# A change to a kernel

A Trainium2 kernel in raw Bass. Each change is traced through the code before it is run; then its result is given, and at the end why.

## The inputs

The reference program's inputs, by name, type and shape:

~~~text
x: float32 [50000, 128]
src: int32 [25000]
dst: int32 [25000]
edge_attr_128: float32 [25000, 128]
edge_type_8: int32 [25000]
edge_weight: float32 [25000]
L0_gnn_w1a: float32 [128, 64]
L0_gnn_b1a: float32 [64]
L0_gnn_w1b: float32 [64, 64]
L0_gnn_b1b: float32 [64]
L0_gnn_w2a: float32 [64, 256]
L0_gnn_b2a: float32 [256]
L0_gnn_w2b: float32 [256, 256]
L0_gnn_b2b: float32 [256]
L0_gnn_wl: float32 [256, 128]
L0_gnn_bl: float32 [128]
L1_gnn_bases: float32 [4, 128, 128]
L1_gnn_w_comp: float32 [8, 4]
L2_gnn_W: float32 [128, 128]
L2_gnn_bias: float32 [128]
L3_gnn_W: float32 [3, 128, 128]
L3_gnn_att_src: float32 [3, 128]
L3_gnn_att_dst: float32 [3, 128]
L3_gnn_W_e: float32 [3, 128, 128]
L3_gnn_att_edge: float32 [3, 128]
L3_gnn_bias: float32 [3, 128]
L3_gnn_ln_gamma: float32 [3, 128]
L3_gnn_ln_beta: float32 [3, 128]
~~~

## The kernel

This version passes the check below. Parts that the changes do not touch are left out, as marked.

~~~python
from contextlib import ExitStack
import numpy as np
import concourse.bass as bass
from concourse import mybir
F32 = mybir.dt.float32
I32 = mybir.dt.int32
BF16 = mybir.dt.bfloat16
ALU = mybir.AluOpType
ACT = mybir.ActivationFunctionType
AXX = mybir.AxisListType.X
N = 50000
E = 25000
D = 128
H = 64
CE = 127
G4 = 4
ROWP = 100
CHUNKS = 2 * ROWP
AG = CHUNKS // G4
SLOTS = 128 * CHUNKS
GN = 128 * G4
DG = -(-N // GN)
NPAD = DG * GN
# ... lines 24 to 30 stand in the diff
    full = (count - 1) // UN
    for i in range(UN * first):
        step(i // UN, i % UN)
    with eng.Fori(first, full) as k:
        for u in range(UN):
            step(k, u)
    for i in range(full * UN, count + lag):
        step(i // UN, i % UN)
def live(k, u, lag, count):
    return not isinstance(k, int) or 0 <= UN * k + u - lag < count
def wait(eng, sem, value):
    if not isinstance(value, int) or value > 0:
        eng.wait_ge(sem, value)
class Chain:
    def __init__(self, eng, sem, per):
        self.eng, self.sem, self.per, self.j = eng, sem, per, per
# ... lines 47 to 53 left out
    def last(self, hold=None):
        if hold:
            hold(self.eng, (self.sem, self.n * self.per + self.j))
# ... lines 57 to 61 left out
class Net:
# ... lines 63 to 65 left out
    def scope(self, phase):
        ctx = ExitStack()
        nc = self.nc
        def sb(name, shape, dt=F32):
            return ctx.enter_context(nc.sbuf_tensor(f"{phase}_{name}", shape, dt))
# ... lines 71 to 73 left out
        def sem(name):
            sems.append(nc.alloc_semaphore(name=f"{phase}_{name}"))
            return sems[-1]
# ... lines 77 to 84 left out
        def sb(n, shape, dt=F32):
            return mem.enter_context(nc.sbuf_tensor(f"{name}_{n}", shape, dt))
# ... lines 87 to 89 left out
    def allocate(self, ctx):
        nc = self.nc
        self.begun = ctx.enter_context(nc.semaphore("begun"))
        def sb(name, shape, dt=F32):
            return ctx.enter_context(nc.sbuf_tensor(name, shape, dt))
        def dram(name, rows, width, dt=F32):
            return nc.dram_tensor(name, (rows, width), dt, kind="Internal").ap()
        self.ident = sb("ident", [128, 128])
        self.iota = sb("iota", [128, 128])
        self.msgs = sb("msgs", [128, CHUNKS, XW])
        self.slot_id = sb("slot_id", [128, CHUNKS], I32)
        self.q = sb("q", [128, CHUNKS])
        self.src_i = sb("src_i", [128, CHUNKS], I32)
        self.dst_i = sb("dst_i", [128, CHUNKS], I32)
        self.own_i = sb("own_i", [128, CHUNKS], I32)
# ... lines 105 to 110 stand in the diff
        self.dis = sb("dis", [128, CHUNKS])
        self.att_s = sb("att_s", [128, CHUNKS, 3])
        self.w_edge = sb("w_edge", [128, CHUNKS])
        self.w_self = sb("w_self", [128, CHUNKS])
# ... lines 115 to 137 left out
        self.t2 = dram("t_h1", SLOTS + NPAD, H)
        self.t3 = dram("t_x1", SLOTS + NPAD, D)
        self.t4 = dram("t_x2", SLOTS + 128, D)
        self.th = [dram(f"t_gat{l}", SLOTS + NPAD, XW) for l in range(3)]
        self.x3 = dram("t_x3", SLOTS + NPAD, D)
# ... lines 143 to 149 stand in the diff
        for sem, value in waits:
            wait(eng, sem, value)
    def slots(self, t, k, u, lag=0):
        v = t[0:SLOTS, :].rearrange("(p c) f -> p c f", p=128)
        return v[:, bass.ds((UN * k + u - lag) * G4, G4), :]
    def nodes(self, t, k, u, lag=0, base=SLOTS):
        v = t[base:base + NPAD, :].rearrange("(g p j) f -> g p j f", p=128, j=G4)
        return v[bass.ds(UN * k + u - lag, 1), :, :, :].rearrange("g p j f -> p (g j) f")
    def weights_parts(self, sb, ps, sem):
# ... lines 159 to 166 left out
        loaded, ready, folded, turned, kept, made = (
            sem("w_loaded"), sem("ready"), sem("folded"), sem("w_turned"), sem("kept"), sem("made"))
        zeroed, stored, centred, columns = sem("zeroed"), sem("stored"), sem("centred"), sem("columns")
# ... lines 170 to 197 left out
        def store(sp):
            sp.wait_ge(zeroed, 1)
            sp.dma_start(self.t4[SLOTS:SLOTS + 128, :], spread[:, 3, :]).then_inc(stored, 16)
            sp.wait_ge(loaded, 16 * len(loads))
            sp.wait_ge(stored, 16)
        def fill(pool):
# ... lines 204 to 206 left out
            nc.gpsimd.memset(spread[:, 3, :], 0.0).then_inc(zeroed, 1)
            nc.gpsimd.memset(begin[:], 0.0).then_inc(self.begun, 1)
            pool.wait_ge(ready, 3)
            nc.gpsimd.affine_select(out=self.ident[:], in_=self.ident[:], compare_op=ALU.not_equal,
                                    fill=1.0, base=0, pattern=[[-1, 128]],
                                    channel_multiplier=1).then_inc(ready, 1)
            nc.gpsimd.iota(self.iota[:], pattern=[[1, 128]], base=0, channel_multiplier=0,
                           allow_small_or_imprecise_dtypes=True).then_inc(ready, 1)
        def fold(dve):
# ... lines 216 to 228 left out
            for n, c in enumerate((b2b[:, 0:1], b2b[:, 1:2], bcol[:, 0:1], bcol[:, 1:2])):
                if n == 3:
                    dve.wait_ge(stored, 16)
# ... lines 232 to 269 left out
        def turn(pe):
# ... lines 271 to 276 left out
            nc.tensor.transpose(p_x[:, 3 * D:4 * D], wgr[:], self.ident[:]).then_inc(turned, 1)
# ... lines 278 to 294 left out
    def segments_parts(self, sb, ps, sem):
# ... lines 296 to 305 left out
        deg_tmp = sb("nodes", [128, NPAD // 128], I32)
# ... lines 307 to 309 left out
        loaded, cleared, told, v, turned, rows_done, gone = (
            sem("loaded"), sem("cleared"), sem("told"), sem("v"), sem("turned"), sem("rows_done"), sem("gone"))
# ... lines 312 to 324 left out
        def load(sp):
            sp.wait_ge(cleared, 4)
            for dst, src in dst_loads + other_loads:
                sp.dma_start(dst, src).then_inc(loaded, 16)
# ... lines 329 to 342 stand in the diff
            nc.gpsimd.memset(raw[:].rearrange("p a b -> p (a b)"), 0).then_inc(cleared, 1)
            nc.gpsimd.memset(wr[:], 0.0).then_inc(cleared, 1)
            nc.gpsimd.memset(row[:].rearrange("p a b -> p (a b)"), 0.0).then_inc(cleared, 1)
        def tell(pool):
            nc.gpsimd.iota(halves(pos[:]), pattern=[[0, 2], [1, 128]], base=0, channel_multiplier=0,
                           allow_small_or_imprecise_dtypes=True).then_inc(told, 1)
            nc.gpsimd.iota(deg_tmp[:], pattern=[[1, NPAD // 128]], base=SLOTS,
                           channel_multiplier=NPAD // 128).then_inc(told, 1)
# ... lines 351 to 356 stand in the diff
        def find(dve):
            count = [0]
            def after(ins):
                count[0] += 1
# ... lines 361 to 367 stand in the diff
            at = lambda t: halves(t[:])[:, :, 1:128]
            nc.vector.tensor_tensor(at(start), cur, halves(dstf[:, 0:RE]), ALU.not_equal).then_inc(v, 1)
            nc.vector.tensor_tensor(at(self.end), cur, halves(dstf[:, 2:RE + 2]), ALU.not_equal).then_inc(v, 1)
            nc.vector.tensor_copy(halves(row[:, 0])[:, :, 1:128], halves(raw[:, 0])).then_inc(v, 1)
            nc.vector.tensor_scalar(halves(row[:, 1])[:, :, 1:128], cur, float(N - 1), None, ALU.min).then_inc(v, 1)
            nc.vector.tensor_copy(halves(row[:, 3])[:, :, 1:128], halves(wr[:])).then_inc(v, 1)
            nc.vector.tensor_copy(halves(row[:, 4])[:, :, 1:128], halves(raw[:, 1])).then_inc(v, 1)
            count[0] += 6
            dve.wait_ge(v, count[0])
            nc.vector.tensor_scalar(self.notend[:], self.end[:], -1.0, 1.0, ALU.mult, ALU.add).then_inc(v, 1)
            nc.vector.tensor_scalar(self.startneg[:], start[:], -BIG, None, ALU.mult).then_inc(v, 1)
            nc.vector.tensor_scalar(halves(row[:, 2])[:, :, 1:128], cur, float(-FAR), None, ALU.add).then_inc(v, 1)
            nc.vector.tensor_tensor(tmp[:], self.end[:], pos[:], ALU.mult).then_inc(v, 1)
            count[0] += 4
            dve.wait_ge(v, count[0])
# ... lines 383 to 403 left out
            dve.wait_ge(turned, 1)
            both = lambda t: t.rearrange("q (p j) -> q j p", j=2)
            of = lambda n: p[n][:, 0:CHUNKS].rearrange("q (j p) -> q j p", j=2)
            nc.vector.tensor_copy(both(self.src_i[:]), of(0)).then_inc(v, 1)
            nc.vector.tensor_copy(both(self.dst_i[:]), of(1)).then_inc(v, 1)
            nc.vector.tensor_copy(both(self.own_i[:]), of(2)).then_inc(v, 1)
            nc.vector.tensor_copy(both(wcol[:]), of(3)).then_inc(v, 1)
            nc.vector.tensor_copy(both(ty[:]), of(4)).then_inc(v, 1)
            nc.vector.tensor_copy(both(self.q[:]), of(5)).then_inc(v, 1)
            nc.vector.tensor_copy(self.flag_rows[:].rearrange("o a b -> o (a b)"), p[6][0:1, 0:2 * ROWP]).then_inc(v, 1)
# ... lines 414 to 420 stand in the diff
            for n in range(6):
                for j in range(2):
                    nc.tensor.transpose(p[n][:, j * ROWP:(j + 1) * ROWP], row[:, n, j * 128:(j + 1) * 128], idp)
            nc.tensor.transpose(p[6][0:1, 0:ROWP], self.preneg[:, 255:256], idp)
            nc.tensor.transpose(p[6][0:1, ROWP:2 * ROWP], self.open[:, 0:1], idp).then_inc(turned, 1)
# ... lines 426 to 428 left out
        ctx, sb, ps, sem = self.scope("st")
# ... lines 430 to 456 left out
    def gather_group(self, pool, k, u, count, idx, stage, staged, table, ring, width, arrived, freed, **bound):
        nc = self.nc
        def put(k, u):
            if not isinstance(k, int) or k > 0:
                pool.wait_ge(arrived[u], 16 * G4 * k)
            i = UN * k + u
            nc.gpsimd.tensor_copy(stage[:, u, :], idx[:, bass.ds(i * G4, G4)]).then_inc(staged, 1)
# ... lines 464 to 466 left out
        if not isinstance(i, int) or i + 1 < count:
            put(k + (u + 1) // UN, (u + 1) % UN)
        self.hold(pool, (staged, i + 1), *freed(k, u))
        for j in range(G4):
            nc.gpsimd.indirect_dma_start(
                out=ring[:, u, j, 0:width], out_offset=None, in_=table,
                in_offset=bass.IndirectOffsetOnAxis(ap=stage[:, u, j:j + 1], axis=0), **bound).then_inc(arrived[u], 16)
    def resident_gather(self, idx, table, width, arrived, chunks=range(CHUNKS), **bound):
        for c in chunks:
# ... lines 476 to 520 stand in the diff
        if part == 0:
            for j in range(G4):
                last = nc.vector.bn_stats(out=st[:, j, :], in_=rows(j))
            chain.put(last)
        elif part == 1:
            chain.last(self.hold)
# ... lines 527 to 538 left out
    def norm_apply(self, out, rows, rs, nb, tiles=range(G4)):
        for j in tiles:
            last = self.nc.scalar.activation(out[:, j, :], rows[:, j, :], ACT.Identity,
                                             bias=nb[:, j:j + 1], scale=rs[:, j:j + 1])
# ... lines 543 to 549 stand in the diff
            x = sb("x", [128, UN, G4, D])
            xt = sb("xt", [D, GN]); ha = sb("ha", [D, GN // 2]); ht = sb("ht", [D, GN // 2]); hh = sb("hh", [D, 2, 2, GN])
            h1 = sb("h1", [128, 2, G4, H])
            r = sb("r", [128, 2, G4, D]); x1 = sb("x1", [128, 2, G4, D]); v = sb("v", [128, 2, G4, D])
            x3 = sb("x3", [128, 2, G4, D]); x3t = sb("x3t", [D, GN]); h0 = sb("h0", [128, 2, G4, XW])
# ... lines 555 to 561 left out
            arrived = [sem(f"arrived{u}") for u in range(UN)]
            out2, out3, outx, outh = ([sem(f"{n}{u}") for u in range(2)] for n in ("out2_", "out3_", "outx_", "outh_"))
            names = ("pe_xt", "act_xt", "pe_a", "act_a", "pe_b", "act_b", "pe_h1", "dve_h1", "pe_c", "act_c",
                     "pe_o", "dve_r", "dve_inv", "act_rs", "dve_nb", "act_x1", "dve_v", "dve_inv2", "act_rs2",
                     "dve_nb2", "act_x3", "pe_x3t", "act_x3t", "pe_h0", "dve_h0", "link1", "link2", "cleared")
            s = {n: sem(n) for n in names}
            last_rows = (N - (DG - 1) * GN) // G4
            @block.sync
            def _(sp):
                sp.wait_ge(s["cleared"], 1)
                def step(k, u):
                    i = UN * k + u
                    if live(k, u, 0, DG):
                        wait(sp, s["dve_r"], i - UN + 1)
                        if isinstance(i, int) and i == DG - 1:
                            sp.dma_start(x[0:last_rows, u], a["x"][(DG - 1) * GN:N, :].rearrange("(p j) f -> p j f", j=G4)).then_inc(arrived[u], 16)
                        else:
                            t = a["x"][0:(DG - 1) * GN, :].rearrange("(g p j) f -> g p j f", p=128, j=G4)
                            sp.dma_start(x[:, u], t[bass.ds(i, 1)].rearrange("g p j f -> p (g j) f")).then_inc(arrived[u], 16)
                    for lag, done, table, rows, sems in ((2, "dve_h1", self.t2, h1, out2), (5, "act_x1", self.t3, x1, out3),
                                                         (7, "act_x3", self.x3, x3, outx), (9, "dve_h0", self.th[0], h0, outh)):
                        if live(k, u, lag, DG):
                            w = (u - lag) % 2
                            sp.wait_ge(s[done], i - lag + 1)
                            sp.dma_start(self.nodes(table, k, u, lag), rows[:, w]).then_inc(sems[w], 16)
                steps(sp, DG, 9, step, 3)
                for o in (out2, out3, outx, outh):
                    self.all_stored(sp, o, DG)
# ... lines 590 to 597 stand in the diff
                    i = UN * k + u
                    def folded(tiles):
                        if live(k, u, 2, DG):
                            if tiles[0] == 0:
                                pe.wait_ge(s["act_c"], i - 1)
                                wait(pe, s["dve_r"], i - 2)
# ... lines 604 to 617 left out
                    if live(k, u, 1, DG):
                        self.hold(pe, (s["act_a"], i), (s["dve_h1"], i - 1))
                        nc.tensor.matmul(p_b[:, 0:256], self.w1b2[:], ha[:], start=True, stop=True).then_inc(s["pe_b"], 1)
                    if live(k, u, 0, DG):
                        pe.wait_ge(arrived[u], 16 * (k + 1))
# ... lines 623 to 633 left out
                    if live(k, u, 0, DG):
                        pe.wait_ge(s["act_xt"], i + 1)
                        wait(pe, s["act_a"], i)
                        for b in range(2):
                            m = nc.tensor.matmul(p_a[b * H:(b + 1) * H, 0:256], self.w1a[:], xt[:, b * 256:(b + 1) * 256], start=True, stop=True)
                        m.then_inc(s["pe_a"], 1)
# ... lines 640 to 652 left out
            def _(act):
                def step(k, u):
# ... lines 655 to 663 left out
                    if live(k, u, 1, DG):
                        act.wait_ge(s["pe_b"], i)
                        wait(act, s["pe_c"], i - 1)
                        wait(act, s["pe_h1"], i - 1)
                        nc.scalar.activation(ht[:], p_b[:, 0:256], ACT.Relu, bias=self.b1b2[:]).then_inc(s["act_b"], 1)
                    if live(k, u, 0, DG):
                        act.wait_ge(s["pe_xt"], i + 1)
                        wait(act, s["pe_a"], i)
# ... lines 672 to 704 left out
            def _(dve):
                link1 = Chain(dve, s["link1"], 7)
                link2 = Chain(dve, s["link2"], 3)
                def step(k, u):
# ... lines 709 to 735 left out
                    if live(k, u, 3, DG):
# ... lines 737 to 739 left out
                        nc.vector.tensor_tensor(r[:, w3 % 2].rearrange("p a b -> p (a b)"), p_o[:],
                                                x[:, w3].rearrange("p a b -> p (a b)"), ALU.add).then_inc(s["dve_r"], 1)
                    rows_out(0)
                    if live(k, u, 3, DG):
                        dve.wait_ge(s["dve_r"], i - 2)
# ... lines 745 to 776 left out
    def select_group(self, m, k, u, lag, weight=None, tiles=range(G4)):
# ... lines 778 to 795 left out
    def ring_gather(self, nc, pool, sb, sem, idx, table, width, ring, arrived, freeing, per, count=AG, **bound):
# ... lines 797 to 803 left out
    def stored(self, eng, sems, k, u, lag):
        n = UN * k + u - lag
        if len(sems) == UN:
            if not isinstance(n, int):
                eng.wait_ge(sems[(u - lag) % UN], 16 * (k + (u - lag) // UN))
            elif n >= UN:
                eng.wait_ge(sems[n % UN], 16 * (n // UN))
        elif not isinstance(n, int):
            eng.wait_ge(sems[(u - lag) % 2], 16 * (2 * k + (u - lag) // 2))
        elif n >= 2:
            eng.wait_ge(sems[n % 2], 16 * (n // 2))
    def stored_rows(self, eng, sem, times):
        wait(eng, sem, 16 * G4 * times)
    def all_stored(self, eng, sems, count):
        for w, sem in enumerate(sems):
            eng.wait_ge(sem, 16 * ((count + len(sems) - 1 - w) // len(sems)))
    def hidden(self, g):
        t = self.msgs[0:H].rearrange("p (g c) f -> p g (c f)", c=G4)
# ... lines 822 to 835 stand in the diff
            rows = sb("rows", [128, UN + 1, G4, D]); tr = sb("tr", [D, 2, GN]); et_c = sb("et_c", [128, CHUNKS, 3])
            pick = sb("pick", [128, 8, CHUNKS])
            tmp = pick[:, 0:3]; e4, sums = (xd[0:ROWP, 2 * n:2 * n + 2].rearrange("p a b c -> p (a b c)").rearrange("p (n k) -> p n k", n=4) for n in range(2))
# ... lines 839 to 865 stand in the diff
                        wait(sp, s["pe_e"], i - UN + 1)
                        if isinstance(i, int) and i == 0:
                            sp.wait_ge(s["blank"], 2)
                            sp.dma_start(rows[1:128, 0, 0, :], attr[0:CE, :]).then_inc(s["first_e"], 16)
                            sp.dma_start(rows[:, 0, 1:G4, :], bass.AP(tensor=attr.tensor, offset=(CE - 1) * D,
                                                                      ap=[[D, 128], [CE * D, G4 - 1], [1, D]])).then_inc(arrivede[0], 16)
                        elif isinstance(i, int) and i == AG - 1:
                            sp.dma_start(rows[0:tail + 1, UN, 0, :], attr[i * G4 * CE - 1:E, :]).then_inc(s["last_e"], 16)
                        else:
                            v = bass.AP(tensor=attr.tensor, offset=(G4 * CE - 1) * D,
                                        ap=[[G4 * CE * D, AG - 2], [D, 128], [CE * D, G4], [1, D]])
                            sp.dma_start(rows[:, u], v[bass.ds(i - 1, 1)].rearrange("g p j f -> p (g j) f")).then_inc(arrivede[u], 16)
                    if live(k, u, 3, AG):
                        w = (u - 3) % 2
                        sp.wait_ge(s["dve_b"], i - 2)
                        sp.dma_start(self.slots(self.xd, k, u, 3), xb[:, w]).then_inc(outb[w], 16)
                    if live(k, u, 6, AG):
                        w = u % 2
                        sp.wait_ge(s["dve_h"], i - 5)
                        sp.dma_start(self.slots(self.t2, k, u, 6), h1[:, w]).then_inc(out2[w], 16)
                steps(sp, AG, 6, step, 2)
                self.all_stored(sp, out2, AG)
                self.all_stored(sp, outb, AG)
# ... lines 889 to 895 stand in the diff
                    times = 16 * (k + (0 if u < 1 else 1))
                    if live(k, u, 1, AG):
                        wait(pe, s["dve_s"], i - 2)
                        for j in range(G4):
                            t = nc.tensor.transpose(p_t[:, w, j * D:(j + 1) * D], msg((i - 1) * G4 + j), self.ident[:])
                        t.then_inc(s["pe_t"], 1)
                    if live(k, u, 3, AG):
                        pe.wait_ge(s["dve_r"], i - 2)
# ... lines 904 to 910 stand in the diff
                        t.then_inc(s["pe_x"], 1)
                        wait(pe, s["act_e"], i - 1)
                        if isinstance(i, int) and i == AG:
                            pe.wait_ge(s["last_e"], 16)
                            g = UN
                        else:
                            if isinstance(i, int) and i == 1:
                                pe.wait_ge(s["first_e"], 16)
                            pe.wait_ge(arrivede[v], times)
# ... lines 920 to 922 left out
                        t.then_inc(s["pe_e"], 1)
                    if live(k, u, 4, AG):
                        pe.wait_ge(s["act_a"], i - 3)
                        wait(pe, s["act_b"], i - 4)
                        nc.tensor.matmul(p_b[0:H, :], self.w1b[:], ha[:], start=True, stop=True).then_inc(s["pe_b"], 1)
                    if live(k, u, 2, AG):
                        pe.wait_ge(s["act_e"], i - 1)
                        wait(pe, s["dve_e"], i - 2)
                        for j in range(G4):
                            t = nc.tensor.matmul(p_r[:, 3 * j:3 * j + 3], tr[:, u % 2, j * D:(j + 1) * D], self.ve[:], start=True, stop=True)
                        t.then_inc(s["pe_r"], 1)
                    if live(k, u, 5, AG):
                        pe.wait_ge(s["act_b"], i - 4)
# ... lines 936 to 938 left out
                        t.then_inc(s["pe_h"], 1)
                for i in range(AG + 5):
                    step(i // UN, i % UN)
                pe.wait_ge(s["dve_e"], AG)
# ... lines 943 to 953 left out
                pe.wait_ge(s["runs"], 1)
                for n in range(4):
                    t = nc.tensor.matmul(p_b[0:ROWP, n:n + 1], run4[0:1, n, 0:ROWP], one[:], start=True, stop=True)
                t.then_inc(s["pe_in"], 1)
                pe.wait_ge(s["fixed"], 1)
# ... lines 959 to 962 left out
                t.then_inc(s["pe_cols"], 1)
            @block.scalar
            def _(act):
                def step(k, u):
                    i = UN * k + u
                    if live(k, u, 1, AG):
                        act.wait_ge(s["pe_e"], i)
                        wait(act, s["pe_r"], i - 2)
                        nc.scalar.activation(tr[:, (u - 1) % 2], p_e[:], ACT.Copy).then_inc(s["act_e"], 1)
                    if live(k, u, 3, AG):
                        act.wait_ge(s["pe_a"], i - 2)
                        wait(act, s["pe_b"], i - 3)
                        nc.scalar.activation(ha[:], p_a[0:H, :], ACT.Relu, bias=self.b1a[:]).then_inc(s["act_a"], 1)
                    if live(k, u, 4, AG):
                        act.wait_ge(s["pe_b"], i - 3)
                        nc.scalar.activation(self.hidden(i - 4), p_b[0:H, :], ACT.Relu, bias=self.b1b[:]).then_inc(s["act_b"], 1)
# ... lines 979 to 982 left out
            def _(dve):
                count = [0]
                def after(ins):
                    count[0] += 1
                    ins.then_inc(s["mix"], 1)
                    dve.wait_ge(s["mix"], count[0])
                nc.vector.memset(rows[:, 0, 0, :], 0.0).then_inc(s["blank"], 1)
                nc.vector.memset(rows[:, UN].rearrange("p b c -> p (b c)"), 0.0).then_inc(s["blank"], 1)
                for r in range(8):
                    nc.vector.tensor_scalar(pick[:, r], self.ty[:], float(r), None, ALU.is_equal).then_inc(s["mix"], 1)
                nc.vector.memset(one[:], 1.0).then_inc(s["mix"], 1)
                nc.vector.memset(run4[:], 0.0).then_inc(s["mix"], 1)
                count[0] += 10
                dve.wait_ge(s["mix"], count[0])
# ... lines 997 to 1002 left out
                def step(k, u):
                    i = UN * k + u
                    if live(k, u, 2, AG):
                        dve.wait_ge(s["pe_x"], i - 1)
                        dve.wait_ge(s["dve_s"], i - 1)
                        wait(dve, s["pe_a"], i - 3)
                        nc.vector.tensor_tensor(rt[:, u % 2], p_x[:], at[:, u % 2], ALU.add).then_inc(s["dve_r"], 1)
                    if live(k, u, 1, AG):
                        v, w = (u - 1) % UN, (u - 1) % 2
                        dve.wait_ge(s["pe_t"], i)
                        dve.wait_ge(arrivedf[v], 16 * (k + (0 if u < 1 else 1)))
                        wait(dve, s["dve_r"], i - 2)
                        if isinstance(i, int) and i == 1:
                            first = 0.0
                        else:
                            self.hold(dve, (s["dve_s"], i - 1))
# ... lines 1019 to 1025 stand in the diff
                        dve.wait_ge(s["pe_r"], i - 1)
                        nc.vector.tensor_copy(et_c[:, bass.ds((i - 2) * G4, G4), :],
                                              p_r[:, 0:3 * G4].rearrange("p (c l) -> p c l", l=3)).then_inc(s["dve_e"], 1)
                    if live(k, u, 5, AG):
                        w = (u - 5) % 2
                        dve.wait_ge(s["pe_h"], i - 4)
                        self.stored(dve, out2, k, u, 5)
# ... lines 1033 to 1039 left out
                dve.wait_ge(s["mix"], count[0])
# ... lines 1041 to 1050 left out
                last.then_inc(s["runs"], 1)
                dve.wait_ge(s["pe_in"], 1)
# ... lines 1053 to 1056 left out
                last.then_inc(s["fixed"], 1)
                dve.wait_ge(s["pe_cols"], 1)
                for n in range(4):
                    nc.vector.tensor_copy(self.deg[:, :, n].rearrange("q (p j) -> q j p", j=2),
                                          p_t[:, n // 2, (n % 2) * 256:(n % 2) * 256 + CHUNKS].rearrange("q (j p) -> q j p", j=2)).then_inc(s["mix"], 1)
                count[0] += 4
                dve.wait_ge(s["mix"], count[0])
# ... lines 1064 to 1068 left out
                dve.wait_ge(s["fin"], 3)
                for l in range(3):
                    nc.vector.tensor_tensor(self.deg[:, :, 1 + l], self.deg[:, :, 1 + l], tmp[:, 1, :], ALU.mult).then_inc(s["fin"], 1)
# ... lines 1072 to 1077 stand in the diff
        ctx, sb, ps, sem = self.scope("dg")
# ... lines 1079 to 1087 stand in the diff
        with ctx:
            ring = sb("ring", [128, UN, G4, H]); xd = sb("xd", [128, UN, G4, D]); fl = sb("fl", [128, UN, GN], BF16)
            at = sb("at", [H, 2, GN]); rt = sb("rt", [H, 2, GN])
            hh = sb("hh", [D, 2, 2, GN]); y = sb("y", [128, UN, G4, D]); x1 = sb("x1", [128, 2, G4, D])
# ... lines 1092 to 1098 left out
            out3 = [sem(f"out3_{u}") for u in range(2)]
# ... lines 1100 to 1104 left out
            def _(pool):
                self.ring_gather(nc, pool, sb, sem, self.row_i, self.t2, H, ring, garr, s["pe_t"], 1)
            @block.sync
            def _(sp):
                def step(k, u):
                    i = UN * k + u
                    if live(k, u, 0, AG):
                        wait(sp, s["dve_s"], i - UN + 1)
                        f = self.flags[bass.ds(i * GN, GN)].rearrange("(o n) -> o n", o=1).to_broadcast([128, GN])
                        sp.dma_start(fl[:, u], f).then_inc(arrivedf[u], 16)
                    if live(k, u, 3, AG):
                        w = (u - 3) % UN
                        wait(sp, s["dve_y"], i - 3 - UN + 1)
                        sp.dma_start(xd[:, w], self.slots(self.xd, k, u, 3)).then_inc(arrivedx[w], 16)
                    if live(k, u, 8, AG):
                        w = u % 2
                        sp.wait_ge(s["act_x1"], i - 7)
                        sp.dma_start(self.slots(self.t3, k, u, 8), x1[:, w]).then_inc(out3[w], 16)
# ... lines 1123 to 1125 left out
            def _(pe):
                def step(k, u):
# ... lines 1128 to 1138 left out
                    def first(t):
                        if live(k, u, 3, AG):
                            if t == 0:
                                pe.wait_ge(s["dve_r"], i - 2)
# ... lines 1143 to 1145 left out
                    if live(k, u, 1, AG):
# ... lines 1147 to 1150 left out
                        t.then_inc(s["pe_t"], 1)
# ... lines 1152 to 1216 left out
                        nc.vector.tensor_tensor_scan(at[:, w], fl[0:H, f], p_t[0:H, w], start, ALU.mult, ALU.add).then_inc(s["dve_s"], 1)
# ... lines 1218 to 1220 left out
                        nc.vector.tensor_tensor(rt[:, u % 2], self.hidden(i - 2), at[:, u % 2], ALU.add).then_inc(s["dve_r"], 1)
# ... lines 1222 to 1230 left out
    def phase_rgcn(self):
        nc = self.nc
        ctx, sb, ps, sem = self.scope("rg")
        with ctx:
            ring = sb("ring", [128, UN, G4, D]); x1 = sb("x1", [128, UN, G4, D])
# ... lines 1236 to 1241 left out
            arrived = [sem(f"arrived{u}") for u in range(UN)]
            outx = [sem(f"outx_{u}") for u in range(UN)]; outz = [sem(f"outz_{u}") for u in range(2)]
# ... lines 1244 to 1248 left out
            def _(pool):
                stage = sb("g_stage", [128, UN, G4], I32)
                staged = sem("g_staged")
                def step(k, u):
# ... lines 1253 to 1256 left out
                    if live(k, u, 8, AG):
# ... lines 1258 to 1260 left out
                        else:
                            times = n // 2 if isinstance(n, int) else 2 * k + (u - 8) // 2
# ... lines 1263 to 1437 left out
    def gat_rows_out(self, rows, p_h, inv=None, half=(0, 1)):
# ... lines 1439 to 1445 left out
    def gat_att(self, rows, p_h, group, half=(0, 1)):
# ... lines 1447 to 1450 left out
    def phase_gcn(self):
        nc = self.nc
        ctx, sb, ps, sem = self.scope("gc")
        with ctx:
            ring = sb("ring", [128, UN, G4, D]); x2 = sb("x2", [128, UN, G4, D]); fl = sb("fl", [128, UN, GN], BF16)
# ... lines 1456 to 1460 left out
            arrived = [sem(f"arrived{u}") for u in range(UN)]
            arrivedf = [sem(f"arrivedf{u}") for u in range(UN)]
            outx = [sem(f"outx_{u}") for u in range(UN)]; outh = [sem(f"outh_{u}") for u in range(2)]
# ... lines 1464 to 1469 left out
                self.ring_gather(nc, pool, sb, sem, self.row4_i, self.t4, D, ring, garr, s["pe_t"], 1)
# ... lines 1471 to 1563 left out
                        nc.vector.tensor_tensor(x2[:, w], x2[:, w], self.each(self.bg[:]), ALU.add).then_inc(s["dve_b"], 1)
# ... lines 1565 to 1584 left out
                        nc.vector.tensor_tensor_scan(at[:, w], fl[:, f], p_t[:, w], start, ALU.mult, ALU.add).then_inc(s["dve_s"], 1)
# ... lines 1586 to 1596 left out
    def phase_gat_nodes(self, layer):
        nc = self.nc
        last_layer = layer == 2
        ctx, sb, ps, sem = self.scope(f"n{layer}")
        with ctx:
# ... lines 1602 to 1604 left out
            arrived = [sem(f"arrived{u}") for u in range(UN)]
            outs = [sem(f"outs{u}") for u in range(UN)]
            got = sem("got")
# ... lines 1608 to 1745 left out
    def phase_gat_weights(self, layer):
        nc = self.nc
        ctx, sb, ps, sem = self.scope(f"s{layer}")
        with ctx:
# ... lines 1750 to 1801 left out
            def _(dve):
                count = [0]
                def after(ins):
                    count[0] += 1
                    ins.then_inc(v, 1)
                    dve.wait_ge(v, count[0])
# ... lines 1808 to 1886 left out
    def phase_gat_sums(self, layer):
        nc = self.nc
        last_layer = layer == 2
        ctx, sb, ps, sem = self.scope(f"a{layer}")
        with ctx:
# ... lines 1892 to 1895 left out
            arrived = [sem(f"arrived{u}") for u in range(UN)]
# ... lines 1897 to 1934 left out
            if last_layer:
                @block.gpsimd
                def _(pool):
                    def step(k, u):
                        i = UN * k + u
                        if live(k, u, 8, AG):
# ... lines 1941 to 1944 left out
                            for j in range(G4):
                                nc.gpsimd.indirect_dma_start(
                                    out=self.out, out_offset=bass.IndirectOffsetOnAxis(ap=stage[:, u, j:j + 1], axis=0),
                                    in_=res[:, u, j, :], in_offset=None, bounds_check=N - 1,
                                    oob_is_err=False).then_inc(outs[u], 16)
# ... lines 1950 to 2032 left out
                        nc.vector.tensor_tensor_scan(tt[:, v], fl[:, v], p_t[:, v % 2], first, ALU.mult, ALU.add).then_inc(s["dve_s"], 1)
# ... lines 2034 to 2104 left out
~~~

## The check

Each version is built for the chip and then run in the instruction-level simulator with its race detector on. The run must end, and the outputs must be finite and agree with the reference within bounds. A version can fail by a data race, a semaphore race, a deadlock, NaN or inf, wrong values, a read of memory that it has not written, or a refusal by the build. The simulator fills memory that was never written with NaN and refuses most reads of bytes that still belong to an earlier tile.

## Change 1, to the kernel above

~~~diff
--- before.py
+++ after.py
@@ -24,7 +24,7 @@
 XW = D + 4
 RE = 2 * CE
 EPS = 1e-5
-FAR = 65535
+FAR = 1 << 17
 BIG = 1e30
 UN = 4
 def steps(eng, count, lag, step, first=1):
@@ -105,6 +105,7 @@
         self.row_i = sb("row_i", [128, CHUNKS], I32)
         self.row4_i = sb("row4_i", [128, CHUNKS], I32)
         self.zero_id = sb("zero_id", [128, CHUNKS], I32)
+        self.put_i = sb("put_i", [128, CHUNKS], I32)
         self.ty = sb("ty", [128, CHUNKS]); self.wcol = sb("wcol", [128, CHUNKS]); self.wcomp = sb("wcomp", [128, 8, 4])
         self.coef = sb("coef", [128, 4, CHUNKS])
         self.deg = sb("deg", [128, CHUNKS, 4])
@@ -143,7 +144,7 @@
         self.xd = dram("t_xd", SLOTS, D)
         self.x2 = dram("t_x2s", SLOTS, D)
         self.flags = nc.dram_tensor("t_flags", (SLOTS,), BF16, kind="Internal").ap()
-        self.where = dram("t_where", NPAD, 1, I32)
+        self.where = dram("t_where", NPAD + SLOTS, 1, I32)
     def hold(self, eng, *waits):
         waits = [(sem, v if isinstance(v, int) else eng.to_reg(v)) for sem, v in waits]
         eng.wait_ge(self.begun, 1)
@@ -329,14 +330,11 @@
             sp.dma_start(wcomp[:], a["L1_gnn_w_comp"].rearrange("(o r) b -> o r b", o=1).to_broadcast([128, 8, 4])).then_inc(loaded, 16)
         def store(sp, zeroes):
             sp.wait_ge(told, 2)
-            sp.dma_start(self.where.rearrange("(p t) o -> p (t o)", p=128), deg_tmp[:]).then_inc(gone, 16)
+            sp.dma_start(self.where[0:NPAD].rearrange("(p t) o -> p (t o)", p=128), deg_tmp[:]).then_inc(gone, 16)
             sp.wait_ge(zeroes, 16)
-            for n in range(2):
-                sp.dma_start(self.msgs[0:1, n * ROWP:(n + 1) * ROWP, 0:D],
-                             self.t4[SLOTS:SLOTS + ROWP, :].rearrange("(o c) f -> o c f", o=1)).then_inc(gone, 16)
             sp.wait_ge(flagged, 1)
             sp.dma_start(self.flags.rearrange("(p k) -> p k", p=ROWP), goes16[:]).then_inc(gone, 16)
-            sp.wait_ge(gone, 64)
+            sp.wait_ge(gone, 32)
             sp.wait_ge(loaded, 16 * n_loads)
         def clear(pool):
             nc.gpsimd.memset(dst_raw[:], FAR).then_inc(cleared, 1)
@@ -351,6 +349,8 @@
             nc.gpsimd.iota(self.slot_id[:], pattern=[[1, CHUNKS]], base=0,
                            channel_multiplier=CHUNKS).then_inc(told, 1)
             nc.gpsimd.iota(self.zero_id[:], pattern=[[0, CHUNKS]], base=SLOTS, channel_multiplier=1).then_inc(told, 1)
+            nc.gpsimd.iota(self.put_i[:], pattern=[[1, CHUNKS]], base=NPAD,
+                           channel_multiplier=CHUNKS).then_inc(told, 1)
             nc.gpsimd.memset(self.end[:], 0.0).then_inc(told, 1)
             nc.gpsimd.memset(start[:], 0.0).then_inc(told, 1)
             nc.gpsimd.memset(self.startneg[:], 0.0).then_inc(told, 1)
@@ -361,7 +361,7 @@
                 ins.then_inc(v, 1)
                 dve.wait_ge(v, count[0])
             dve.wait_ge(loaded, 16 * n_loads)
-            dve.wait_ge(told, 7)
+            dve.wait_ge(told, 8)
             after(nc.vector.tensor_copy(dstf[:], dst_raw[:]))
             after(nc.vector.memset(dstf[0:1, 0:1], -1.0))
             cur = halves(dstf[:, 1:RE + 1])
@@ -414,7 +414,10 @@
             count[0] += 7
             dve.wait_ge(v, count[0])
             after(nc.vector.tensor_scalar(self.flag_goes[:], self.flag_rows[:, 0, :], -1.0, None, ALU.is_gt))
-            after(nc.vector.memset(self.src_i[0:1, :], FAR))
+            nc.vector.memset(self.src_i[0:1, :], 0).then_inc(v, 1)
+            nc.vector.tensor_tensor(self.put_i[:], self.own_i[:], self.put_i[:], ALU.min).then_inc(v, 1)
+            count[0] += 2
+            dve.wait_ge(v, count[0])
         def turn(pe):
             pe.wait_ge(rows_done, 1)
             idp = self.ident[0:ROWP, 0:ROWP]
@@ -476,45 +479,41 @@
             self.nc.gpsimd.indirect_dma_start(
                 out=self.msgs[:, c, 0:width], out_offset=None, in_=table,
                 in_offset=bass.IndirectOffsetOnAxis(ap=idx[:, c:c + 1], axis=0), **bound).then_inc(arrived, 16)
-    def slot_gathers(self, pool, ring, sem):
+    def slot_gathers(self, pool, ring, sem, arrived, turned, copied):
         nc, a = self.nc, self.a
         got, mapped = sem("g_got"), sem("g_mapped")
-        arrived, stored = ([sem(f"g_{n}{u}") for u in range(UN)] for n in ("arrived", "stored"))
-        lag = 2
-        self.msgs_got = got
-        self.rows_stored = [(stored[u], 16 * ((AG - u + UN - 1) // UN)) for u in range(UN)]
-        self.resident_gather(self.src_i, a["x"], D, got, bounds_check=N - 1, oob_is_err=False)
-        for i in range(AG + lag):
-            if i < AG:
-                u = i % UN
-                if i >= UN:
-                    self.hold(pool, (stored[u], 16 * (i // UN)))
-                for j in range(G4):
-                    nc.gpsimd.indirect_dma_start(
-                        out=ring[:, u, j, :], out_offset=None, in_=a["x"],
-                        in_offset=bass.IndirectOffsetOnAxis(ap=self.dst_i[:, i * G4 + j:i * G4 + j + 1], axis=0)).then_inc(arrived[u], 16)
-            if i >= lag:
-                n = i - lag
-                pool.wait_ge(arrived[n % UN], 16 * G4 * (n // UN + 1))
-                pool.dma_start(self.slots(self.xd, n // UN, n % UN), ring[:, n % UN]).then_inc(stored[n % UN], 16)
+        self.map_taken, self.zeroed = sem("g_taken"), sem("g_zeroed")
+        def rows(i):
+            u = i % UN
+            if i >= UN:
+                pool.wait_ge(turned, i - UN + 1)
+                pool.wait_ge(copied, i - UN + 1)
+            for j in range(G4):
+                nc.gpsimd.indirect_dma_start(
+                    out=ring[:, u, j, :], out_offset=None, in_=a["x"],
+                    in_offset=bass.IndirectOffsetOnAxis(ap=self.dst_i[:, i * G4 + j:i * G4 + j + 1], axis=0)).then_inc(arrived[u], 16)
+        def look(c):
+            nc.gpsimd.indirect_dma_start(
+                out=self.row_i[:, c:c + 1], out_offset=None, in_=self.where,
+                in_offset=bass.IndirectOffsetOnAxis(ap=self.src_i[:, c:c + 1], axis=0)).then_inc(self.map_taken, 16)
+        self.resident_gather(self.src_i, a["x"], D, got)
         for c in range(CHUNKS):
             nc.gpsimd.indirect_dma_start(
-                out=self.where, out_offset=bass.IndirectOffsetOnAxis(ap=self.own_i[:, c:c + 1], axis=0),
-                in_=self.slot_id[:, c:c + 1], in_offset=None, bounds_check=N - 1, oob_is_err=False).then_inc(mapped, 16)
-        for row_store, times in self.rows_stored:
-            pool.wait_ge(row_store, times)
+                out=self.where, out_offset=bass.IndirectOffsetOnAxis(ap=self.put_i[:, c:c + 1], axis=0),
+                in_=self.slot_id[:, c:c + 1], in_offset=None).then_inc(mapped, 16)
+        for i in range(UN):
+            rows(i)
         pool.wait_ge(got, 16 * CHUNKS)
+        for n in range(2):
+            pool.dma_start(self.msgs[0:1, n * ROWP:(n + 1) * ROWP, 0:D],
+                           self.t4[SLOTS:SLOTS + ROWP, :].rearrange("(o c) f -> o c f", o=1)).then_inc(self.zeroed, 16)
         pool.wait_ge(mapped, 16 * CHUNKS)
-    def map_gathers(self, pool, sem):
-        nc = self.nc
-        self.map_taken, blank = sem("g_taken"), sem("g_blank")
-        nc.gpsimd.memset(self.row_i[:], SLOTS + N).then_inc(blank, 1)
-        pool.wait_ge(blank, 1)
-        for c in range(CHUNKS):
-            nc.gpsimd.indirect_dma_start(
-                out=self.row_i[:, c:c + 1], out_offset=None, in_=self.where,
-                in_offset=bass.IndirectOffsetOnAxis(ap=self.src_i[:, c:c + 1], axis=0),
-                bounds_check=N - 1, oob_is_err=False).then_inc(self.map_taken, 16)
+        ahead = CHUNKS - (AG - UN)
+        for c in range(ahead):
+            look(c)
+        for i in range(UN, AG):
+            rows(i)
+            look(ahead + i - UN)
         pool.wait_ge(self.map_taken, 16 * CHUNKS)
     def norm_part(self, part, rows, st, mv, inv, chain):
         nc = self.nc
@@ -543,7 +542,7 @@
         return last
     def each(self, row):
         return row.rearrange("p (o f) -> p o f", o=1).to_broadcast([128, G4, row.shape[1]])
-    def dense_part(self, block, sem, ring, pool_sem):
+    def dense_part(self, block, sem, pool_program):
         nc, a = self.nc, self.a
         mem, sb, ps = self.part("de")
         with mem:
@@ -590,8 +589,7 @@
             @block.gpsimd
             def _(pool):
                 nc.gpsimd.memset(x[:].rearrange("p a b c -> p (a b c)"), 0.0).then_inc(s["cleared"], 1)
-                self.slot_gathers(pool, ring, pool_sem)
-                self.map_gathers(pool, pool_sem)
+                pool_program(pool)
             @block.tensor
             def _(pe):
                 def step(k, u):
@@ -822,14 +820,14 @@
         if isinstance(g, int):
             return t[:, g, 0:GN]
         return t[:, bass.ds(g, 1), 0:GN].rearrange("p o f -> p (o f)")
-    def gin1_part(self, block, sem):
+    def gin1_part(self, block, sem, xd, arrived, turned, copied):
         nc, a = self.nc, self.a
         mem, sb, ps = self.part("g1")
         attr = a["edge_attr_128"]
         tail = E - (AG - 1) * G4 * CE
         assert 0 < tail < CE
         with mem:
-            xd = sb("xd", [128, UN, G4, D]); fl = sb("fl", [128, UN, GN], BF16)
+            fl = sb("fl", [128, UN, GN], BF16)
             at = sb("at", [D, 2, GN]); rt = sb("rt", [D, 2, GN]); ha = sb("ha", [H, GN]);
             xb = sb("xb", [128, 2, G4, D])
             h1 = sb("h1", [128, 2, G4, H])
@@ -839,27 +837,22 @@
             edge4 = sb("edge4", [1, 4, ROWP]); run4 = sb("run4", [1, 4, ROWP + 1]); in4 = sb("in4", [ROWP, 4]); one = sb("one", [1, 1])
             p_t = ps("p_t", (128, 2, 512)); p_x, p_e, p_r, p_a, p_b, p_h = (
                 ps(n) for n in ("p_x", "p_e", "p_r", "p_a", "p_b", "p_h"))
-            arrived = [sem(f"arrived{u}") for u in range(UN)]
             arrivedf = [sem(f"arrivedf{u}") for u in range(UN)]
             arrivede = [sem(f"arrivede{u}") for u in range(UN)]
             out2 = [sem(f"out2_{u}") for u in range(2)]; outb = [sem(f"outb_{u}") for u in range(2)]
-            names = ("pe_t", "pe_x", "pe_e", "pe_r", "pe_a", "pe_b", "pe_h", "act_e", "act_a", "act_b", "dve_s", "dve_r", "dve_e",
+            names = ("pe_t", "pe_e", "pe_r", "pe_a", "pe_b", "pe_h", "act_e", "act_a", "act_b", "dve_s", "dve_r", "dve_e",
                      "dve_h", "fin", "root", "least", "blank", "first_e", "last_e", "mix", "pe_rows", "rows4", "pe_ends",
-                     "runs", "pe_in", "fixed", "pe_cols", "dve_b", "blank_rows")
+                     "runs", "pe_in", "fixed", "pe_cols", "blank_rows")
             s = {n: sem(n) for n in names}
+            s["pe_x"], s["dve_b"] = turned, copied
             idp = self.ident[0:ROWP, 0:ROWP]
             msg = lambda c: self.msgs[:, bass.ds(c, 1), 0:D].rearrange("p o f -> p (o f)")
             @block.sync
             def _(sp):
                 sp.dma_start(self.t2[SLOTS + N:SLOTS + N + 128, :], self.t4[SLOTS:SLOTS + 128, 0:H]).then_inc(s["blank_rows"], 16)
-                for row_store, times in self.rows_stored:
-                    sp.wait_ge(row_store, times)
                 def step(k, u):
                     i = UN * k + u
                     if live(k, u, 0, AG):
-                        wait(sp, s["pe_x"], i - UN + 1)
-                        wait(sp, s["dve_b"], i - UN + 1)
-                        sp.dma_start(xd[:, u], self.slots(self.xd, k, u)).then_inc(arrived[u], 16)
                         wait(sp, s["dve_s"], i - UN + 1)
                         f = self.flags[bass.ds(i * GN, GN)].rearrange("(o n) -> o n", o=1).to_broadcast([128, GN])
                         sp.dma_start(fl[:, u], f).then_inc(arrivedf[u], 16)
@@ -889,7 +882,7 @@
                 sp.wait_ge(s["blank_rows"], 16)
             @block.tensor
             def _(pe):
-                pe.wait_ge(self.msgs_got, 16 * CHUNKS)
+                pe.wait_ge(self.zeroed, 32)
                 def step(k, u):
                     i = UN * k + u
                     v, w = (u - 1) % UN, (u - 1) % 2
@@ -904,7 +897,7 @@
                         wait(pe, s["act_a"], i - 3)
                         nc.tensor.matmul(p_a[0:H, :], self.w1a[:], rt[:, (u - 3) % 2], start=True, stop=True).then_inc(s["pe_a"], 1)
                     if live(k, u, 1, AG):
-                        pe.wait_ge(arrived[v], times)
+                        pe.wait_ge(arrived[v], G4 * times)
                         wait(pe, s["dve_r"], i - 1)
                         for j in range(G4):
                             t = nc.tensor.transpose(p_x[:, j * D:(j + 1) * D], xd[:, v, j, :], self.ident[:])
@@ -1019,7 +1012,7 @@
                             first = at[:, u % 2, GN - 1:GN]
                         nc.vector.tensor_tensor_scan(at[:, w], fl[:, v], p_t[:, w], first, ALU.mult, ALU.add).then_inc(s["dve_s"], 1)
                     if live(k, u, 2, AG):
-                        dve.wait_ge(arrived[(u - 2) % UN], 16 * (k + (0 if u < 2 else 1)))
+                        dve.wait_ge(arrived[(u - 2) % UN], 16 * G4 * (k + (0 if u < 2 else 1)))
                         self.stored(dve, outb, k, u, 2)
                         nc.vector.tensor_tensor(xb[:, u % 2], xd[:, (u - 2) % UN], self.each(self.bc[:]), ALU.add).then_inc(s["dve_b"], 1)
                     if live(k, u, 2, AG):
@@ -1072,6 +1065,8 @@
                 dve.wait_ge(s["root"], 1)
                 nc.vector.tensor_tensor(self.dis[:], self.dis[:], tmp[:, 2, :], ALU.mult).then_inc(s["fin"], 1)
                 dve.wait_ge(self.map_taken, 16 * CHUNKS)
+                nc.vector.memset(self.row_i[0:1, :], SLOTS + N).then_inc(s["least"], 1)
+                dve.wait_ge(s["least"], 1)
                 nc.vector.tensor_tensor(self.row4_i[:], self.row_i[:], self.zero_id[:], ALU.min).then_inc(s["least"], 1)
     def phase_dense_gin1(self):
         nc = self.nc
@@ -1079,9 +1074,11 @@
         with ctx:
             ring = sb("g_ring", [128, UN, G4, D])
             block = ctx.enter_context(nc.Block())
-            self.dense_part(block, lambda n: sem("de_" + n), ring, sem)
+            arrived = [sem(f"g_arrived{u}") for u in range(UN)]
+            turned, copied = sem("g1_turned"), sem("g1_copied")
+            self.dense_part(block, lambda n: sem("de_" + n), lambda pool: self.slot_gathers(pool, ring, sem, arrived, turned, copied))
             nc.multi_engine_barrier([e.engine for e in (nc.sync, nc.tensor, nc.scalar, nc.vector)])
-            self.gin1_part(block, lambda n: sem("g1_" + n))
+            self.gin1_part(block, lambda n: sem("g1_" + n), ring, arrived, turned, copied)
     def phase_gin2(self):
         nc = self.nc
         ctx, sb, ps, sem = self.scope("g2")
~~~

### Trace

1. The diff in order:
 - `FAR` goes 65535 -> 131072.
 - `put_i` [128,200] int32 is added.
 - `self.where` grows to NPAD+SLOTS rows. Its store is limited to `[0:NPAD]`, the msgs zero DMAs leave setup, and `gone` 64 -> 32.
 - `tell` gains an iota into `put_i`; `told` 7 -> 8.
 - `src_i[0:1]` becomes 0, and `put_i` = min(own_i, put_i).
 - `slot_gathers` is rewritten: `ring`, `arrived`, `turned`, `copied`, `zeroed`, `mapped`, `map_taken`. `map_gathers` goes.
 - `dense_part` takes a pool program.
 - `gin1_part` takes the ring as `xd`, loses the SP loads and rescales the `arrived` waits.
 - `row_i[0:1]` is set by DVE, with `least` raised one more.
 - `phase_dense_gin1` builds the shared semaphores.

2. Sizes: GN = 512, DG = 98, NPAD = 50176, SLOTS = 25600, so `where` has 75776 rows. `put_i` starts as 50176 + 200p + c, with maximum 50176 + 25599 = 75775. Is the new FAR above that? 131072 is, while 65535 would have won the `min` for high slots. All values stay below 2^24, which the Trainium skill's Vector page gives as the exact range for integers in the fp32 ALU. The min is therefore exact.

3. Could two scatters hit one `where` row? An end slot owns a distinct node below N and writes that row; every other slot writes its private NPAD+slot row. Row 2 gets `cur + float(-FAR)`; the lines that finish `own_i` are left out. Partition 0 comes from column 0 of `row`, where `end` is memset to 0.0. The old scatter relied on `bounds_check=N - 1` to drop such a slot, so its value lay above N-1. The printed form suggests FAR. No printed line gives a duplicate. Index 75775 is inside the tensor, so dropping the bound is harmless.

4. Padding edges: `dst_raw` is memset to FAR, `cur` is FAR, and `dst_i` is clamped by `float(N - 1)` with ALU.min. `raw` is memset 0, so `src_i` is 0. All indices are legal for `a["x"]` and `where[0:NPAD]`. The last-layer output scatter keeps its `bounds_check=N - 1`, and 131072 exceeds it as 65535 did.

5. `told`: pos, deg_tmp, slot_id, zero_id, put_i, end, start, startneg make 8, equal to the wait. `gone`: the where store and the flags store make 32, equal to the wait. `where[0:NPAD]` with p=128 gives 392 columns, the width of `deg_tmp`.

6. Setup DVE: `count[0] += 7` and a wait cover the copy into `own_i` before the min reads it. The `src_i` memset and the min touch different tensors; two increments, `count[0] += 2`, then the wait. `put_i` in and out is elementwise on the same addresses, int32 in SBUF. Legal.

7. msgs partition 0: the resident gathers now write x[0] there. Is the zeroing after them? `pool.wait_ge(got, 16 * CHUNKS)` waits 3200 = 200*16, then two DMAs of 100 chunks each raise `zeroed` to 32. The source `t4[SLOTS:SLOTS+100]` was stored in setup, and `zeroes` is still waited. PE starts with `pe.wait_ge(self.zeroed, 32)`, which follows `got` through the Pool wait. Both the gather writes and the zero writes precede the PE reads. The ScalarE writes through `hidden` follow `pe_b`, hence the transposes.

8. Ring by hand. rows(0..3) write slots 0..3 with 4 DMAs each, so `arrived[u]` reaches 64. PE at i=1: v=0, times=16, wait 64. PE at i=4: k=1, u=0, v=3, times=16, wait 64, the first use of slot 3. PE at i=5: v=0, times=32, wait 128. Last, i=50: k=12, u=2, v=1, times=16*13=208, wait 832; slot 1 holds groups 1,5,...,49, thirteen uses, 832. DVE at i=2: slot 0, wait 64*(0+1). DVE at i=5, group 3: k=1, u=1, slot 3, wait 64. Each agrees.

9. Is slot reuse guarded? rows(4) waits `turned` >= 1 and `copied` >= 1: group 0 transposed by PE and copied by DVE. rows(49) waits 46 on both, which is group 45, slot 1. Both readers have then passed the 64r wait, so the next increments cannot meet an older wait. Partial fills are never waited. The SWDGE completion warning about two in-flight uses of one semaphore is met, since each slot has its own and the four DMAs of one group are waited in full.

10. With the SP load and `rows_stored` waits removed, who else needed them? SP still stores `xb` to `self.xd` after `dve_b`, and nobody in the printed gin1 code reads `self.xd` any more. `fl` keeps its `dve_s` wait. `e4` and `sums` alias `xd` slots: rt of the last group waits `pe_x` = 50, and the last gather had arrived before it. No later gather lands there.

11. Lifetime: does Pool outlive dense memory? The four-engine barrier excludes Pool, but Pool's only dense buffer is `x`, cleared first and signalled. `ring` comes from the outer scope, so gin1 allocations cannot overlay it.

12. Cycle check: PE group 0 needs zeroed and `arrived[0]`, both issued before Pool's first `turned` wait, and edge data, which come from SP. DVE waits `map_taken` only after its step loop, and Pool needs at most `turned` = 46 for rows(49). The dense part needs only `cleared`. No cycle.

13. Map: `pool.wait_ge(mapped, 3200)` precedes every `look`. ahead = 200-46 = 154; i=4 looks at 154, i=49 looks at 199. All 200 columns are gathered, with 3200 on `map_taken`. DVE waits 3200, writes `row_i[0:1]` = 75600, waits `least` 1, then the min reads it. This assumes `least` is zero before; no printed line raises it earlier. Partition 0 thus ends as before, pointing at the zeroed t2 rows.

14. Names: `self.zeroed` and `self.map_taken` are set inside the dense Pool function, as `msgs_got` was. The `g1_turned` and `g1_copied` names are not duplicated by any printed `sem("g1_"+n)`. Semaphore count falls. SBUF grows 800 bytes in other phases, while gin1 loses an 8 KiB `xd`. The full total cannot be formed from the printed lines.

15. Weighing: the riskiest access is Pool's gather straight into `ring` while gin1 reads it. It is closed by `pool.wait_ge(turned, i - UN + 1)` and `pool.wait_ge(copied, i - UN + 1)`. The remaining doubt is in left-out lines (the rest of `own_i`, `least`, SBUF room). No fault follows from the printed code, so the forecast is a pass.

Verdict before the run: it passes the check (chance of passing: 82 in 100).

### Result

The version failed with a data race.

~~~text
RaceCondition: Single-core race (core 0)
WRITE(g1_pick) without proper synchronization with prior op READ(de_h0) that updates dg_de_outh_0 to 784, but this WRITE only waited on dg_de_outh_0 >= 768 since its last clear or decrement (1 increments before that are not counted). The prior op is SDMA packets on HWDGE queue of SP (qSPDynamicHW) engines 0,1,2,3,4,5,6,7,8,9,10,11,12,13,14,15 (#501 on engine 0).
Prior Instruction I-620 :  SP DMACopy wait:S[dg_de_dve_h0]>=97 out=[dt.float32@t_gat0_set+9867264:[[528, 128], [1, 528]]] in=[dt.float32@de_h0_set:[[1056, 128], [1, 528]]] queue=qSPDynamicHW mode=Copy oob_is_err=True cce_op=AluOpType.bypass single_packet=False ant_dge_precooked=True  update:S[dg_de_outh_0]+=16
Current Instruction I-8021 : DVE TensorScalarPtr out=[dt.float32@g1_pick_set+800:[[1600, 128], [1, 200]]] in=[dt.float32@ty_set:[[200, 128], [1, 200]], 4] op0=AluOpType.is_equal reverse0=False op1=AluOpType.bypass reverse1=False apply_transpose=False is_tensor_scalar_addr=False is_scalar_tensor_tensor=False is_tensor_tensor_scan=False negate_second_output=False  update:S[dg_g1_mix]++1
~~~

## Trying a fix

DVE's `pick` memory overlaps `h0` while SP may still store it. Group 96's store raises `outh_0` to 49*16 = 784; DVE is credited with 768, its reuse wait for that slot. SP awaits 784 in `all_stored`, but the message shows the barrier not carrying that to DVE; why is not printed. Dropping 8192-byte `xd` from gin1 set this off: by printed sizes `pick` starts at 37216 instead of 45408, and `h0` spans 40960 to 45184. Row 4, `g1_pick_set+800`, covers 40416 to 41216, the first overlap. A repair must order DVE after the last stores. Padding would only hide the dependence, so DVE should wait directly, before the `rows` memsets too, which overlay stored `h1` and `x1`.

~~~diff
--- before.py
+++ after.py
@@ -561,4 +561,5 @@
             arrived = [sem(f"arrived{u}") for u in range(UN)]
             out2, out3, outx, outh = ([sem(f"{n}{u}") for u in range(2)] for n in ("out2_", "out3_", "outx_", "outh_"))
+            self.dense_out = (out2, out3, outx, outh)
             names = ("pe_xt", "act_xt", "pe_a", "act_a", "pe_b", "act_b", "pe_h1", "dve_h1", "pe_c", "act_c",
                      "pe_o", "dve_r", "dve_inv", "act_rs", "dve_nb", "act_x1", "dve_v", "dve_inv2", "act_rs2",
@@ -980,4 +981,6 @@
                     ins.then_inc(s["mix"], 1)
                     dve.wait_ge(s["mix"], count[0])
+                for o in self.dense_out:
+                    self.all_stored(dve, o, DG)
                 nc.vector.memset(rows[:, 0, 0, :], 0.0).then_inc(s["blank"], 1)
                 nc.vector.memset(rows[:, UN].rearrange("p b c -> p (b c)"), 0.0).then_inc(s["blank"], 1)
~~~

DVE now waits for 784 on all eight dense store semaphores before its first gin1 write, so every `h0`, `x3`, `x1` and `h1` read precedes the `rows` and `pick` writes. SP issues those stores without needing any gin1 work, so no cycle arises, and no semaphore or SBUF byte is added. The remaining risk is a second overlap exposed by the moved layout, or a fault in left-out lines. Chance of passing: 77 in 100.

The patched version passed the check.

The run confirms that the direct DVE waits clear this race; the patched version was not run on a chip. The wait is real ordering, redundant only if the kept barrier already gives it, and no part of the change is given up. The `out2`, `out3` and `outx` waits were not tested alone, and the message named `outh_0` only. By the layout, row 7 of `pick` also covers part of slot 1 of `h0`, whose last store raises `outh_1`. "its reuse wait for that slot" is likely: that DVE line is left out.

## Why change 1 failed

The deciding rule comes from the message: a write into reused memory has to be ordered after the last store's reads of it, and the wait for 768 did not count the increment to 784 that ends that store. The Trainium skill's DMA page agrees that only the full count means the transfer is done. Before the change `pick` began 224 bytes past `h0`, so these lines did not depend on that order. Chip harm is unclear: it depends on whether the barrier really holds the DVE behind SP.

The trace in hindsight. Step 14 noted "gin1 loses an 8 KiB `xd`" and used it only for room. It never asked which dense buffers the shifted gin1 tensors now cover. Step 11 stopped short beside it: what it says of the outer `ring` and Pool's `x` stands, but it did not examine the reuse of the other dense buffers, including those that SP stores read. Step 15 then left doubt only for lines not printed, so its "No fault follows from the printed code" passed over this overlap.

In the passing kernel, `tr` and `et_c` covered `h0`, and they are written only behind SP-issued edge loads, which follow SP's own waits. Its two first memsets of `rows` fell on slot 1 of dense `x1` and of `x3`, which SP also stores. A likely reason that these passed is ring order: at i = 104 SP issues the `x3` store of group 97 before the `h0` store of group 95. A DVE reuse wait for group 95, on a left-out line, would then cover the earlier reads in the same rings, but not the `h0` stores of groups 96 and 97.

That the barrier would earn no credit is not visible in the code, but the new overlap of `pick` with `h0` was. The step 8 counts stand.

To carry over. When a change adds, removes, resizes or moves a tensor in a part that reuses an earlier part's SBUF, recompute both layouts. For each new overlap with a DMA source, find what orders the first writer after the last store's reads, such as a wait for the full count on that engine, or a chain of waits from an engine that made one. A wait for the full count of a later DMA on the same rings also covers the earlier reads there.
